# A change to a kernel

A Trainium2 kernel in raw Bass. Each change is traced through the code before it is run; then its result is given, and at the end why.

## The inputs

The reference program's inputs, by name, type and shape:

~~~text
L0_attn_x: float32 [8, 1024, 256]
L0_attn_W_dt: float32 [256, 256]
L0_attn_b_dt: float32 [256]
L0_attn_W_B: float32 [8, 256]
L0_attn_W_C: float32 [8, 256]
L0_attn_A_log: float32 [256, 8]
L0_attn_D_param: float32 [256]
L0_ffn_gate_w: float32 [15, 256]
L0_ffn_fc1_w: float32 [15, 512, 256]
L0_ffn_fc1_b: float32 [15, 512]
L0_ffn_geglu_mult: float32 [15, 256]
L0_ffn_fc2_w: float32 [15, 256, 256]
L0_ffn_fc2_b: float32 [15, 256]
L0_ffn_s_fc1_w: float32 [1024, 256]
L0_ffn_s_fc1_b: float32 [1024]
L0_ffn_s_geglu_mult: float32 [512]
L0_ffn_s_fc2_w: float32 [256, 512]
L0_ffn_s_fc2_b: float32 [256]
~~~

## The kernel

This version passes the check below. Parts that the changes do not touch are left out, as marked.

~~~python
from contextlib import ExitStack
import concourse.bass as bass
from concourse import mybir
F32 = mybir.dt.float32
I32 = mybir.dt.int32
U32 = mybir.dt.uint32
BF16 = mybir.dt.bfloat16
ALU = mybir.AluOpType
ACT = mybir.ActivationFunctionType
AX = mybir.AxisListType
ds = bass.ds
P = 128
# ... lines 13 to 19 left out
SEG = 10
TOPK = 3
SLOTS = 4
SLOTS_LOG = 2
class Memory:
    pass
def model_kernel(nc, x, W_dt_t, b_dt, W_bc_t, A_log, D_param, gate_t, fc1_t, fc1_b, mult_t, fc2_t,
                 fc2_b, s_fc1_t, s_fc1_b, s_mult, s_fc2_t, s_fc2_b, out):
    NB, T, D = x.shape
    N = A_log.shape[1]
    E, F = mult_t.shape[1], mult_t.shape[0]
    FS = s_mult.shape[0]
    TOK = NB * T
    TILES = TOK // P
    KD = D // P
    XT = TOK * TOPK // P + E
# ... lines 36 to 40 left out
    GT = 4
    GROUPS = TILES // GT
# ... lines 43 to 46 left out
    x_skip = nc.dram_tensor("x_skip", (TOK, D), F32, kind="Internal").ap()
# ... lines 48 to 54 stand in the diff
            return ctx.enter_context(nc.sbuf_tensor(name, shape, dt))
        phase_sems = []
        phase_no = [0]
        def sem(name):
# ... lines 59 to 64 stand in the diff
            if not isinstance(count, int) or count > 0:
                eng.wait_ge(signal, count)
# ... lines 67 to 87 left out
        def sems(name, n=2):
            return [sem(f"{name}{i}") for i in range(n)]
        bank = ctx.enter_context(nc.psum_tensor("bank", [P, 8, 512], F32))
        arena_x = sb("arena_x", [P, KD * TOK])
        arena_dt = sb("arena_dt", [P, KD * TOK])
        xT = arena_x[:, :].rearrange("p (k t) -> p k t", k=KD)
        dtT = arena_dt[:, :].rearrange("p (k t) -> p k t", k=KD)
        w1 = arena_dt[:, 0:KD * E * 2 * F].rearrange("p (k e f) -> p k (e f)", k=KD, e=E)
        w2 = arena_x[:, 0:KD * E * D].rearrange("p (k e f) -> p k (e f)", k=KD, e=E)
        b1 = arena_x[:, KD * E * D:KD * E * D + E * 2 * F]
        ident = sb("ident", [P, P])
        ones = sb("ones", [P, P])
        minus_half = sb("minus_half", [P, 1])
        half = sb("half", [P, 8])
        expert_no = sb("expert_no", [P, E])
        out_of_bounds = sb("out_of_bounds", [P, 1], I32)
        KS = FS // P
        GN = GT * P
# ... lines 106 to 108 left out
        def shared_expert(phase_sb, weights, g0, n, to, summed_up=None):
            sh = Memory()
            def sb(name, shape):
                return phase_sb(f"{name}_from{g0}", shape)
# ... lines 113 to 117 left out
            sglu = [sb(f"sglu{s}", [P, KS, GN]) for s in range(2)]
# ... lines 119 to 227 left out
        with ExitStack() as part:
            def sb(name, shape, dt=F32):
                return part.enter_context(nc.sbuf_tensor(name, shape, dt))
# ... lines 231 to 237 left out
            def sb(name, shape, dt=F32):
                return weights_part.enter_context(nc.sbuf_tensor(name, shape, dt))
# ... lines 240 to 245 left out
            def sb(name, shape, dt=F32):
                return load_part.enter_context(nc.sbuf_tensor(name, shape, dt))
            CH = GT * P
# ... lines 249 to 501 left out
            def sb(name, shape, dt=F32):
                return fast_part.enter_context(nc.sbuf_tensor(name, shape, dt))
# ... lines 504 to 765 left out
            with nc.If(rescaled > 0):
                nc.all_engine_barrier()
                scan_part = ExitStack()
                def sb(name, shape, dt=F32):
                    return scan_part.enter_context(nc.sbuf_tensor(name, shape, dt))
# ... lines 771 to 926 left out
                def sb(name, shape, dt=F32):
                    return turn_part.enter_context(nc.sbuf_tensor(name, shape, dt))
# ... lines 929 to 933 left out
                with nc.Block() as block:
                    @block.sync
                    def _(sp):
# ... lines 937 to 944 left out
                    def _(act):
# ... lines 946 to 950 left out
                    def _(pe):
# ... lines 952 to 959 left out
                    def _(dve):
                        def body(i):
# ... lines 962 to 964 left out
                            dve.tensor_tensor(x2[:], xs[:], bank[:, 0, 0:D], ALU.add).then_inc(x2_made, 1)
# ... lines 966 to 968 left out
        with ExitStack() as part:
# ... lines 970 to 978 stand in the diff
                              sb("sb2", [P, D]))
            sw1, sb1, sw2, sb2 = shared_weights
# ... lines 981 to 986 stand in the diff
                   for c in range(2)]
            left = KD * E * 2 * F
# ... lines 989 to 1000 left out
            best_f = [sb(f"best_f{c}", [P, GT, TOPK]) for c in range(2)]
# ... lines 1002 to 1004 left out
            CHOSEN = GT * TOPK * E
            def chosen_like(at):
                return arena_x[:, at:at + CHOSEN].rearrange("p (i k e) -> p i k e", i=GT, k=TOPK)
            chosen = [chosen_like(spare + c * CHOSEN) for c in range(2)]
            one_row = chosen_like(spare + 2 * CHOSEN)
# ... lines 1010 to 1012 left out
            taken = [arena_x[:, spare + c * GT * E:spare + (c + 1) * GT * E].rearrange("p (i e) -> p i e", i=GT)
# ... lines 1014 to 1044 stand in the diff
            st_made, ag_made, ep_made, mean_turned, rs_made, off_made, xn2_made, xn2_turned, xnT_made = [sem(n) for n in (
                "st_made", "ag_made", "ep_made", "mean_turned", "rs_made", "off_made", "xn2_made", "xn2_turned",
                "xnT_made")]
            logits_done, logitT_made, logits_turned, logits_kept, best_made, at_made, index_made = [sem(n) for n in (
                "logits_done", "logitT_made", "logits_turned", "logits_kept", "best_made", "at_made", "index_made")]
            chosen_made, taken_made, seen_made, ranked, rank_read, row_step, rows_made = [sem(n) for n in (
# ... lines 1051 to 1072 stand in the diff
                def _(sp):
# ... lines 1074 to 1088 left out
                    with nc.allow_non_contiguous_dma(reason="small constants, once"):
                        sp.dma_start(sb1[:], s_fc1_b.rearrange("(k p) -> p k", p=P)).then_inc(s_loaded, 16)
# ... lines 1091 to 1098 stand in the diff
                        for g in routed_at(q):
# ... lines 1100 to 1112 left out
                def _(pool):
                    def rstds(g):
# ... lines 1115 to 1117 left out
                        pool.tensor_scalar(rstd[c][:], meanvar[c][:, :, 1], EPS, None, ALU.add).then_inc(ep_made, 1)
# ... lines 1119 to 1121 left out
                        pool.tensor_tensor(rstd[c][:], rstd[c][:], minus_half[:].to_broadcast([P, GT]), ALU.pow)\
                            .then_inc(rs_made, 1)
# ... lines 1124 to 1166 stand in the diff
                        pe.wait_ge(xn2_made, g + 1)
# ... lines 1168 to 1180 left out
                    def turn_logits(g):
                        pe.wait_ge(logitT_made, g + 1)
                        for i in range(GT):
# ... lines 1184 to 1196 stand in the diff
                        pe.wait_ge(xnT_made, group_of[j] + 1)
# ... lines 1198 to 1207 left out
                    def fc2(j, p):
                        pe.wait_ge(glu_made, KS * (j + 1))
                        wait(pe, acc_made, 2 * j + p)
                        for i in range(2):
                            for k in range(KS):
                                last = pe.matmul(bank[:, 6, i * D:(i + 1) * D],
                                                 sglu[j % 2][:, k, (2 * p + i) * P:(2 * p + i + 1) * P], sw2[:, k, :],
                                                 start=(k == 0), stop=(k == KS - 1))
# ... lines 1216 to 1221 stand in the diff
                        for g in routed_at(q - 1):
                            logits(g)
# ... lines 1224 to 1230 stand in the diff
                            pe.wait_ge(s_scaled, 1)
                        if 0 <= q < SLOTS_ALL:
# ... lines 1233 to 1242 stand in the diff
                    w2_rows = fc2_t.rearrange("(k p) e d -> p k (e d)", p=P)
                    b1_row, b2_row = fc1_b.rearrange("e f -> (e f)"), fc2_b.rearrange("e d -> (e d)")
# ... lines 1245 to 1269 left out
                    def load_b1(m):
                        at = ds(m * B1P, B1P)
                        act.dma_start(b1[:, at], b1_row[at].partition_broadcast(P)).then_inc(w_loaded, 16)
                    act.preload_act_table_set("gelu_and_others")
                    for q in range(FIRST, LAST):
# ... lines 1275 to 1283 left out
                        for g in routed_at(q + 1):
                            normalise(g)
# ... lines 1286 to 1293 stand in the diff
                            for s in range(2):
# ... lines 1295 to 1298 left out
                        if q == turn_slot(GROUPS - 1) + 5:
                            act.wait_ge(logits_turned, GROUPS)
                            act.wait_ge(ranked, GROUPS)
                            act.wait_ge(rows_made, GROUPS)
                            load_b1(3)
                    act.preload_act_table_set("exp_and_others")
# ... lines 1305 to 1310 stand in the diff
                    def measure(g):
# ... lines 1312 to 1319 left out
                    def three_best(g):
                        dve.wait_ge(logits_turned, g + 1)
                        here = slice(g * GT, (g + 1) * GT)
# ... lines 1323 to 1332 left out
                    def choose(g):
                        s, here = g % 2, slice(g * GT, (g + 1) * GT)
                        dve.wait_ge(at_made, g + 1)
# ... lines 1336 to 1342 stand in the diff
                        dve.wait_ge(chosen_made, g + 1)
# ... lines 1344 to 1347 left out
                        for i in range(GT):
                            wait(dve, seen_made, GT * g + i)
# ... lines 1350 to 1373 stand in the diff
                        s = j % 2
# ... lines 1375 to 1377 left out
                    def add_out(j, p):
                        dve.wait_ge(bias_in, j + 1)
                        dve.wait_ge(o_done, 2 * j + p + 1)
                        dve.tensor_tensor(xm[j % 2][:, 2 * p:2 * p + 2, :], xm[j % 2][:, 2 * p:2 * p + 2, :],
                                          bank[:, 6, :].rearrange("p (i d) -> p i d", i=2), ALU.add).then_inc(acc_made, 1)
                    def scale_w2(m):
                        k, e0, e1 = m // 2, (0, EH)[m % 2], (EH, E)[m % 2]
                        rows_k = w2[:, k, :].rearrange("p (e d) -> p e d", e=E)[:, e0:e1, :]
                        dve.tensor_tensor(rows_k, rows_k, wmul[:, k, e0:e1].unsqueeze(2).to_broadcast([P, e1 - e0, D]),
                                          ALU.mult).then_inc(w_scaled, 1)
                    n = [0]
                    def table(ins):
                        ins.then_inc(table_step, 1)
# ... lines 1391 to 1398 stand in the diff
                        table(dve.tensor_tensor_scan(tiles_to[:], ones[:, 0:E], n_tiles[:], 0.0, ALU.mult, ALU.add))
# ... lines 1400 to 1415 stand in the diff
                        if q == 0:
# ... lines 1417 to 1419 left out
                        for g in routed_at(q - 2):
# ... lines 1421 to 1426 stand in the diff
                            dve.wait_ge(logits_kept, GROUPS)
                            dve.wait_ge(index_made, GROUPS)
                            dve.tensor_tensor(ek[:], all_best[:], all_best[:, :, 0:1].to_broadcast([P, TILES, TOPK]),
                                              ALU.subtract).then_inc(shift_made, 1)
                            dve.tensor_tensor(here, here, all_best[:, :, 0:1].to_broadcast([P, TILES, E]), ALU.subtract)\
                               .then_inc(shift_made, 1)
                        if 0 <= q < SLOTS_ALL:
                            glu(q)
# ... lines 1435 to 1440 stand in the diff
                            if g + 3 < GROUPS:
# ... lines 1442 to 1450 stand in the diff
                    table(dve.tensor_tensor(ek[:], ek[:], z_sum[:].unsqueeze(2).to_broadcast([P, TILES, TOPK]), ALU.mult))
                    table(dve.tensor_reduce(s_sum[:], ek[:], AX.X, ALU.add))
# ... lines 1453 to 1467 stand in the diff
            act_g = [sb(f"act_g{s}", [P, F]) for s in range(2)]
            glu = [sb(f"glu{s}", [P, F]) for s in range(2)]
            gluT = [sb(f"gluT{s}", [P, F // P, P]) for s in range(2)]
# ... lines 1471 to 1480 stand in the diff
                                          "glu_turned", "gluT_made", "ye_done", "ye_made")]
# ... lines 1482 to 1501 stand in the diff
                        pool.wait_ge(ye_made, j + 1)
# ... lines 1503 to 1509 stand in the diff
                        gather(j)
                    for j in range(XT):
# ... lines 1512 to 1516 left out
                    for c in range(NB4):
                        pool.wait_ge(ye_stored[c], 16 * (XT // NB4))
                @block.tensor
                def _(pe):
                    for s in range(2):
# ... lines 1522 to 1532 stand in the diff
# ... lines 1533 to 1561 left out
# ... lines 1562 to 1567 stand in the diff
                    for j in range(XT):
# ... lines 1569 to 1579 left out
                def _(act):
# ... lines 1581 to 1607 left out
                def _(dve):
                    dve.wait_ge(owners_turned, 1)
                    dve.tensor_scalar(exp_f[:].rearrange("o (q s) -> o s q", s=2), bank[0:1, 2:4, 0:XT // 2], float(E - 1), None,
# ... lines 1611 to 1624 stand in the diff
                        e_no = dve.value_load(tile_expert[0:1, ds(j, 1)], min_val=0, max_val=E - 1)
                        dve.wait_ge(h_done, j + 1)
                        wait(dve, glu_made, j - 1)
                        dve.tensor_tensor(hid[s][:], bank[:, 2 + s, :], b1[:, ds(e_no * (2 * F), 2 * F)],
                                          ALU.add).then_inc(hid_made, 1)
                    def gate_glu(c, j):
# ... lines 1631 to 1634 left out
                        dve.tensor_tensor(glu[s][:], hid[s][:, 0:F], act_g[s][:], ALU.mult).then_inc(glu_made, 1)
                    def take_y(c, it, j):
# ... lines 1637 to 1639 left out
# ... lines 1640 to 1645 stand in the diff
                        if not isinstance(j, int) or j + 1 < XT:
# ... lines 1647 to 1655 left out
            def sb(name, shape, dt=F32):
                return part.enter_context(nc.sbuf_tensor(name, shape, dt))
# ... lines 1658 to 1670 left out
            def place(g):
                return order.index(g)
# ... lines 1673 to 1675 left out
            with nc.Block() as block:
                @block.sync
                def _(sp):
# ... lines 1679 to 1796 left out
    shape = a["L0_attn_x"].shape
# ... lines 1798 to 1801 left out
~~~

## The check

Each version is built for the chip and then run in the instruction-level simulator with its race detector on. The run must end, and the outputs must be finite and agree with the reference within bounds. A version can fail by a data race, a semaphore race, a deadlock, NaN or inf, wrong values, a read of memory that it has not written, or a refusal by the build. The simulator fills memory that was never written with NaN and refuses most reads of bytes that still belong to an earlier tile.

## Change 1, to the kernel above

~~~diff
--- before.py
+++ after.py
@@ -48,7 +48,6 @@
     x_mid = nc.dram_tensor("x_mid", (TOK, D), F32, kind="Internal").ap()
     x_norm = nc.dram_tensor("x_norm", (TOK, D), F32, kind="Internal").ap()
     bc_rows = nc.dram_tensor("bc_rows", (2 * N, TOK), F32, kind="Internal").ap()
-    row_table = nc.dram_tensor("row_table", ((E + 1) * TILES * P, 1), F32, kind="Internal").ap()
     choice_out = nc.dram_tensor("choice_out", (TOK * SLOTS + XT * P, D), F32, kind="Internal").ap()
     with ExitStack() as ctx:
         def sb(name, shape, dt=F32):
@@ -59,6 +58,7 @@
             phase_sems.append(nc.alloc_semaphore(f"{name}_of{phase_no[0]}"))
             return phase_sems[-1]
         passed = ctx.enter_context(nc.semaphore("passed"))
+        late_loaded = ctx.enter_context(nc.semaphore("late_loaded"))
         def settle(eng):
             eng.sem_inc(passed, 1)
         def wait(eng, signal, count):
@@ -970,9 +970,8 @@
             def sb(name, shape, dt=F32):
                 return part.enter_context(nc.sbuf_tensor(name, shape, dt))
             weight = sb("weight", [P, TILES, TOPK])
-            row_i = sb("row_i", [P, TILES, TOPK], I32)
+            ids = sb("ids", [P, XT], I32)
             tile_expert = sb("tile_expert", [1, XT], I32)
-            tile_row = sb("tile_row", [P, 2], I32)
             owner = sb("owner", [P, 2])
             b2 = sb("b2", [P, E * D])
             shared_weights = (sb("sw1", [P, KD, 2 * FS]), sb("sb1", [P, 2 * KS]), sb("sw2", [P, KS, D]),
@@ -981,6 +980,8 @@
             route_part = ExitStack()
             def sb(name, shape, dt=F32):
                 return route_part.enter_context(nc.sbuf_tensor(name, shape, dt))
+            W1N, W2N = 8, 4
+            W1P, W2P, B1P = E * 2 * F // W1N, E * D // W2N, E * 2 * F // 4
             late, GD = KD * E * D, GT * D
             x2 = [arena_x[:, late + c * GD:late + (c + 1) * GD].rearrange("p (i d) -> p i d", i=GT) for c in range(4)]
             xn2 = [arena_x[:, late + (4 + c) * GD:late + (5 + c) * GD].rearrange("p (i d) -> p i d", i=GT)
@@ -1014,31 +1015,56 @@
                      for c in range(2)]
             assert spare + 2 * GT * E <= late + E * 2 * F
             seen = [sb(f"seen{c}", [P, GT, E]) for c in range(2)]
-            row_f = sb("row_f", [P, GT, E])
             picked = sb("picked", [P, GT, TOPK])
             ek = weight
             z_sum = sb("z_sum", [P, TILES])
             s_sum = z_sum
-            first_row = sb("first_row", [P, E])
-            ints = sb("ints", [P, TILES * TOPK], I32)
-            choice_i = ints[:].rearrange("p (i k) -> p i k", k=TOPK)
-            choice_all = sb("choice_all", [P, TILES, TOPK])
+            ints = sb("ints", [P, XT], I32)
+            choice_all = sb("choice_all", [P, TILES * TOPK])
             step_f = sb("step_f", [P, TILES])
             two_f = sb("two_f", [P, 2])
             counted = sb("counted", [P, E])
             n_tiles = sb("n_tiles", [P, E])
             tiles_to = sb("tiles_to", [P, E])
             past = sb("past", [P, 2, E])
-            skipped = sb("skipped", [P, 2, E])
-            tiles_ahead = sb("tiles_ahead", [P, 2])
-            tile_row_f = sb("tile_row_f", [P, 2])
             xm = [sb(f"xm{c}", [P, GT, D]) for c in range(2)]
             sgel = sb("sgel", [P, GN])
             sglu = [sb(f"sglu{c}", [P, KS, GN]) for c in range(2)]
             smul = sb("smul", [P, KS])
             wmul = sb("wmul", [P, KD, E])
-            RPP = (E + 1) * TILES // P
-            junk = sglu[1][:].rearrange("p k t -> p (k t)")[:, 0:RPP * P]
+            GK, RING_COLS = GT * TOPK, 8
+            HK, COLS = GK // 2, E * RING_COLS
+            row_i = sb("row_i", [P, GK], I32)
+            slot_block_i = sb("slot_block_i", [P, 2, GK], I32)
+            slot_block = [sb(f"slot_block{c}", [P, 2, GK]) for c in range(2)]
+            column = [sb(f"column{c}", [P, GK]) for c in range(2)]
+            room = [0]
+            def in_b2(shape, parts=P, dt=F32):
+                at, words = room[0], 1
+                for size in shape:
+                    words *= size
+                room[0] += words
+                assert room[0] <= E * D
+                return b2[0:parts, at:at + words]
+            slot_hot = [in_b2([HK, P]).rearrange("p (m c) -> p m c", m=HK) for _ in range(2)]
+            column_hot = [in_b2([HK, COLS]).rearrange("p (m c) -> p m c", m=HK) for _ in range(2)]
+            HOTS = room[0] // XT
+            tile_hot = [b2[0:COLS, (g % HOTS) * XT:(g % HOTS + 1) * XT] for g in range(GROUPS)]
+            empty, ids_f = b2[:, 0:XT], b2[:, XT:2 * XT]
+            number = in_b2([XT])
+            late_out = [in_b2([P], COLS) for _ in range(2)]
+            same_expert, lower_expert = in_b2([COLS], E), in_b2([COLS], E)
+            counts_at = in_b2([GROUPS + 1], E)
+            blocks_at = in_b2([GROUPS + 1], E)
+            first_block = in_b2([GROUPS + 1], COLS)
+            ahead_f = in_b2([GROUPS], COLS)
+            tile_of = in_b2([GROUPS], COLS)
+            ring_no = in_b2([1], COLS)
+            last_w1 = (W1N - 1) * W1P
+            ids_placed = [arena_dt[0:COLS, last_w1 + g * P:last_w1 + (g + 1) * P] for g in range(7)]
+            ids_placed += [arena_dt[0:COLS, E * 2 * F + last_w1 + g * P:E * 2 * F + last_w1 + (g + 1) * P] for g in range(7)]
+            ids_placed += late_out
+            assert len(ids_placed) == GROUPS and 7 * P <= W1P
             x2_loaded, xn2_stored, xm_loaded, stored = sems("x2_loaded", 4), sems("xn2_stored"), sems("xm_loaded"), sems("sh_stored")
             gate_loaded, s_loaded, w2_loaded, w_loaded, s_scaled, w_scaled = [sem(n) for n in (
                 "gate_loaded", "s_loaded", "w2_loaded", "w_loaded", "s_scaled", "w_scaled")]
@@ -1051,22 +1077,22 @@
                 "chosen_made", "taken_made", "seen_made", "ranked", "rank_read", "row_step", "rows_made")]
             gate_done, x_done, gelu_made, glu_made, o_done, bias_in, acc_made = [sem(n) for n in (
                 "gate_done", "x_done", "gelu_made", "glu_made", "o_done", "bias_in", "acc_made")]
-            consts_made, earlier_made, pads_made, junk_made, cleared = [sem(n) for n in (
-                "consts_made", "earlier_made", "pads_made", "junk_made", "cleared")]
-            counts_done, table_step, shift_made, exp_made = [sem(n) for n in (
-                "counts_done", "table_step", "shift_made", "exp_made")]
-            c_sent = sems("c_sent", 4)
+            consts_made, earlier_made, pads_made = [sem(n) for n in ("consts_made", "earlier_made", "pads_made")]
+            table_step, shift_made, exp_made = [sem(n) for n in ("table_step", "shift_made", "exp_made")]
+            hots_made, hots_read, out_kept = [sem(n) for n in (
+                "hots_made", "hots_read", "out_kept")]
+            blocks_made, blocks_spread, tiles_hot, tile_hot_read, ids_kept = [sem(n) for n in (
+                "blocks_made", "blocks_spread", "tiles_hot", "tile_hot_read", "ids_kept")]
             SLOTS_ALL = G1 * KS
-            FIRST, LAST = -4, SLOTS_ALL + 2
+            FIRST, LAST = -4, SLOTS_ALL + 3
             def turn_slot(g):
                 return 5 * g // 2 - 3
             def routed_at(q):
                 return [g for g in range(GROUPS) if turn_slot(g) == q]
             def last_shared_upto(g):
                 return max([j for j in range(G1) if group_of[j] <= g], default=-1)
-            W1N, W2N = 8, 4
-            W1P, W2P, B1P = E * 2 * F // W1N, E * D // W2N, E * 2 * F // 4
-            W_LOADS = W1N + W2N + 4
+            W_LOADS = W1N - 1 + 4
+            CONSTS = 14
             EH = (E + 1) // 2
             with nc.Block() as block:
                 @block.sync
@@ -1091,8 +1117,6 @@
                         sp.dma_start(smul[:], s_mult.rearrange("(k p) -> p k", p=P)).then_inc(s_loaded, 16)
                     sp.dma_start(sw2[:], s_fc2_t.rearrange("(k p) f -> p k f", p=P)).then_inc(s_loaded, 16)
                     sp.dma_start(sb2[:], s_fc2_b.partition_broadcast(P)).then_inc(s_loaded, 16)
-                    sp.wait_ge(junk_made, 1)
-                    sp.dma_start(row_table.rearrange("(p r) o -> p (r o)", p=P), junk).then_inc(cleared, 16)
                     load_xm(0)
                     load_xm(1)
                     for q in range(FIRST, LAST):
@@ -1124,43 +1148,38 @@
                         pool.wait_ge(mean_turned, g + 1)
                         pool.wait_ge(rs_made, g + 1)
                         pool.tensor_tensor(off[c][:], minus_mean[c % 2][:], rstd[c][:], ALU.mult).then_inc(off_made, 1)
-                    def scatter(g):
-                        pool.wait_ge(rows_made, g + 1)
-                        for t in range(g * GT, (g + 1) * GT):
-                            wait(pool, c_sent[t % 4], 48 * (t // 4))
-                            for k in range(TOPK):
-                                pool.indirect_dma_start(
-                                    out=row_table, out_offset=bass.IndirectOffsetOnAxis(ap=row_i[:, t, k:k + 1], axis=0),
-                                    in_=choice_all[:, t, k:k + 1], in_offset=None).then_inc(c_sent[t % 4], 16)
                     rstds(0)
                     pool.memset(earlier, 1.0).then_inc(earlier_made, 1)
-                    pool.memset(junk, float(1 << 20)).then_inc(junk_made, 1)
                     pool.wait_ge(earlier_made, 1)
                     pool.affine_select(out=earlier, in_=earlier, compare_op=ALU.is_gt, fill=0.0,
                                        base=0, pattern=[[1, P]], channel_multiplier=-1).then_inc(earlier_made, 1)
                     rstds(1)
-                    pool.iota(ints[:].rearrange("p (g i k) -> p g i k", i=GT, k=TOPK),
-                              pattern=[[SLOTS * GT * P, GROUPS], [SLOTS, GT], [1, TOPK]], base=0,
-                              channel_multiplier=SLOTS * GT).then_inc(consts_made, 1)
-                    pool.wait_ge(consts_made, 1)
-                    pool.tensor_copy(choice_all[:], choice_i).then_inc(consts_made, 1)
-                    pool.wait_ge(consts_made, 2)
-                    pool.iota(ints[:, 0:TILES], pattern=[[P, TILES]], base=0, channel_multiplier=0).then_inc(consts_made, 1)
-                    pool.wait_ge(consts_made, 3)
-                    pool.tensor_copy(step_f[:], ints[:, 0:TILES]).then_inc(consts_made, 1)
-                    pool.wait_ge(consts_made, 4)
-                    pool.iota(ints[:, 0:2], pattern=[[1, 2]], base=0, channel_multiplier=2).then_inc(consts_made, 1)
-                    pool.wait_ge(consts_made, 5)
-                    pool.tensor_copy(two_f[:], ints[:, 0:2]).then_inc(consts_made, 1)
+                    made = [0]
+                    def const(ins):
+                        ins.then_inc(consts_made, 1)
+                        made[0] += 1
+                        pool.wait_ge(consts_made, made[0])
+                    const(pool.iota(ints[:, 0:TILES * TOPK].rearrange("p (g i k) -> p g i k", i=GT, k=TOPK),
+                                    pattern=[[SLOTS * GT * P, GROUPS], [SLOTS, GT], [1, TOPK]], base=1,
+                                    channel_multiplier=SLOTS * GT))
+                    const(pool.tensor_copy(choice_all[:], ints[:, 0:TILES * TOPK]))
+                    const(pool.iota(ints[:], pattern=[[1, XT]], base=0, channel_multiplier=0))
+                    const(pool.tensor_copy(number, ints[:]))
+                    const(pool.iota(ints[:, 0:TILES], pattern=[[P, TILES]], base=0, channel_multiplier=0))
+                    const(pool.tensor_copy(step_f[:], ints[:, 0:TILES]))
                     rstds(2)
-                    pool.wait_ge(consts_made, 6)
-                    pool.wait_ge(cleared, 16)
+                    const(pool.iota(ints[:, 0:2], pattern=[[1, 2]], base=0, channel_multiplier=2))
+                    const(pool.tensor_copy(two_f[:], ints[:, 0:2]))
+                    const(pool.iota(ints[0:E, 0:COLS], pattern=[[1, E], [0, RING_COLS]], base=0, channel_multiplier=-1))
+                    const(pool.tensor_copy(same_expert, ints[0:E, 0:COLS]))
+                    const(pool.tensor_scalar(lower_expert, same_expert, 0.0, None, ALU.is_gt))
+                    const(pool.tensor_scalar(same_expert, same_expert, 0.0, None, ALU.is_equal))
+                    const(pool.iota(ints[0:COLS, 0:1], pattern=[[0, 1]], base=TILES, channel_multiplier=1))
+                    const(pool.tensor_copy(ring_no, ints[0:COLS, 0:1]))
+                    assert made[0] == CONSTS
                     for g in range(GROUPS):
                         if g + 3 < GROUPS:
                             rstds(g + 3)
-                        scatter(g)
-                    for c in range(4):
-                        pool.wait_ge(c_sent[c], 48 * (TILES // 4))
                 @block.tensor
                 def _(pe):
                     def turn(g):
@@ -1184,13 +1203,27 @@
                             last = pe.transpose(bank[:, 3, i * (E + 1):i * (E + 1) + E], logitT[:, i * P:(i + 1) * P],
                                                 ident[0:E, 0:E])
                         last.then_inc(logits_turned, 1)
-                    def rank(g):
+                    def rank(g, n_placed):
                         pe.wait_ge(seen_made, GT * (g + 1))
                         wait(pe, rank_read, g)
+                        wait(pe, out_kept, n_placed)
+                        pe.matmul(bank[0:E, 7, 64 + g:65 + g], seen[g % 2][:, 0, :], ones[:, 0:1], start=True, stop=True)
+                        if g == GROUPS - 1:
+                            pe.matmul(bank[0:E, 7, 65 + g:66 + g], seen[0][:, 0, :], ones[:, 0:1], start=True, stop=True)
+                            pe.matmul(bank[:, 7, 96:96 + E], ones[:], seen[0][:, 0, :], start=True, stop=True)
                         pe.matmul(bank[:, 7, 0:GT * E], earlier, taken[g % 2].rearrange("p i e -> p (i e)"),
                                   start=True, stop=False)
                         pe.matmul(bank[:, 7, 0:GT * E], ones[:], seen[g % 2][:].rearrange("p i e -> p (i e)"),
                                   start=False, stop=True).then_inc(ranked, 1)
+                    def place(g, n_ranked):
+                        wait(pe, rank_read, n_ranked)
+                        wait(pe, out_kept, g)
+                        for h in range(2):
+                            pe.wait_ge(hots_made, 2 * g + h + 1)
+                            for m in range(HK):
+                                last = pe.matmul(bank[0:COLS, 7, P:2 * P], column_hot[h][:, m, :], slot_hot[h][:, m, :],
+                                                 start=(h == 0 and m == 0), stop=(h == 1 and m == HK - 1))
+                            last.then_inc(hots_read, 1)
                     def fc1(q):
                         j, i = q // KS, q % KS
                         xT_j = xnT[group_of[j] % 4]
@@ -1216,6 +1249,7 @@
                         last.then_inc(o_done, 1)
                     pe.wait_ge(gate_loaded, 16)
                     pe.wait_ge(earlier_made, 2)
+                    n_ranked, n_placed = 0, 0
                     for q in range(FIRST, LAST):
                         for g in routed_at(q):
                             turn(g)
@@ -1224,7 +1258,11 @@
                         for g in routed_at(q - 2):
                             turn_logits(g)
                         for g in routed_at(q - 4):
-                            rank(g)
+                            rank(g, n_placed)
+                            n_ranked += 1
+                        for g in routed_at(q - 8):
+                            place(g, n_ranked)
+                            n_placed += 1
                         j, i = q // KS, q % KS
                         if q == 0:
                             pe.wait_ge(s_loaded, 80)
@@ -1233,10 +1271,15 @@
                             fc1(q)
                         if j >= 1 and i < 2:
                             fc2(j - 1, i)
-                        if turn_slot(GROUPS - 1) + 5 == q:
-                            pe.wait_ge(rank_read, GROUPS)
-                            pe.matmul(bank[:, 7, 64:64 + E], ones[:], seen[0][:, 0, :], start=True, stop=True)\
-                              .then_inc(counts_done, 1)
+                    pe.wait_ge(blocks_made, 1)
+                    pe.matmul(bank[0:COLS, 3, 0:GROUPS], same_expert, blocks_at[:, 0:GROUPS], start=True, stop=True)
+                    pe.matmul(bank[0:COLS, 3, GROUPS:GROUPS + 1], lower_expert, blocks_at[:, GROUPS:GROUPS + 1], start=True,
+                              stop=True).then_inc(blocks_spread, 1)
+                    pe.wait_ge(out_kept, GROUPS)
+                    for g in range(GROUPS):
+                        pe.wait_ge(tiles_hot, g + 1)
+                        pe.matmul(bank[:, 5, 0:XT], ids_placed[g], tile_hot[g], start=(g == 0), stop=(g == GROUPS - 1))\
+                          .then_inc(tile_hot_read, 1)
                 @block.scalar
                 def _(act):
                     w1_rows = fc1_t.rearrange("(k p) e f -> p k (e f)", p=P)
@@ -1286,8 +1329,7 @@
                         if q % 2 == 1 and 0 < q < 2 * W2N:
                             at = ds(q // 2 * W2P, W2P)
                             act.dma_start(w2[:, :, at], w2_rows[:, :, at]).then_inc(w2_loaded, 16)
-                            act.dma_start(b2[:, at], b2_row[at].partition_broadcast(P)).then_inc(w_loaded, 16)
-                        if q % 2 == 1 and 2 * W2N < q < 2 * W2N + 2 * W1N:
+                        if q % 2 == 1 and 2 * W2N < q < 2 * W2N + 2 * (W1N - 1):
                             at = ds((q // 2 - W2N) * W1P, W1P)
                             act.dma_start(w1[:, :, at], w1_rows[:, :, at]).then_inc(w_loaded, 16)
                         if q == turn_slot(GROUPS - 1) + 2:
@@ -1305,6 +1347,11 @@
                     act.wait_ge(shift_made, 2)
                     act.activation(all_logits[:, :, 0:E], all_logits[:, :, 0:E], ACT.Exp).then_inc(exp_made, 1)
                     act.activation(ek[:], ek[:], ACT.Exp).then_inc(exp_made, 1)
+                    act.wait_ge(tile_hot_read, GROUPS)
+                    at = ds(last_w1, W1P)
+                    act.dma_start(w1[:, :, at], w1_rows[:, :, at]).then_inc(late_loaded, 16)
+                    act.wait_ge(ids_kept, 1)
+                    act.dma_start(b2[:], b2_row.partition_broadcast(P)).then_inc(late_loaded, 16)
                     act.wait_ge(w_loaded, 16 * W_LOADS)
                 @block.vector
                 def _(dve):
@@ -1336,7 +1383,7 @@
                         dve.tensor_copy(all_best[:, here, :], best[s][:, :, 0:TOPK])
                         dve.tensor_copy(best_f[s][:], best_at[s][:, :, 0:TOPK]).then_inc(index_made, 1)
                         dve.wait_ge(index_made, g + 1)
-                        wait(dve, row_step, 2 * (g - 1))
+                        wait(dve, row_step, 5 * (g - 1))
                         dve.tensor_tensor(
                             chosen[s], expert_no[:].unsqueeze(1).unsqueeze(2).to_broadcast([P, GT, TOPK, E]),
                             best_f[s][:].unsqueeze(3).to_broadcast([P, GT, TOPK, E]), ALU.is_equal).then_inc(chosen_made, 1)
@@ -1350,24 +1397,50 @@
                             onto = seen[s][:, i + 1, :] if i + 1 < GT else seen[1 - s][:, 0, :]
                             dve.tensor_tensor(onto, seen[s][:, i, :], taken[s][:, i, :], ALU.add).then_inc(seen_made, 1)
                     def rows(g):
-                        s, here = g % 2, slice(g * GT, (g + 1) * GT)
+                        s = g % 2
                         dve.wait_ge(ranked, g + 1)
-                        dve.tensor_tensor(row_f[:], bank[:, 7, 0:GT * E].rearrange("p (i e) -> p i e", e=E),
-                                          first_row[:].unsqueeze(1).to_broadcast([P, GT, E]), ALU.add).then_inc(rank_read, 1)
-                        dve.wait_ge(rank_read, g + 1)
-                        dve.tensor_tensor(one_row, chosen[s], row_f[:].unsqueeze(2).to_broadcast([P, GT, TOPK, E]),
-                                          ALU.mult).then_inc(row_step, 1)
-                        dve.wait_ge(row_step, 2 * g + 1)
+                        dve.tensor_tensor(one_row, chosen[s],
+                                          bank[:, 7, 0:GT * E].rearrange("p (i e) -> p i e", e=E).unsqueeze(2)
+                                          .to_broadcast([P, GT, TOPK, E]), ALU.mult).then_inc(row_step, 1)
+                        if g == GROUPS - 1:
+                            dve.tensor_copy(counted[:], bank[:, 7, 96:96 + E])
+                            dve.tensor_scalar(counts_at[:, GROUPS:GROUPS + 1], bank[0:E, 7, 65 + g:66 + g], float(P - 1), None,
+                                              ALU.add)
+                        dve.tensor_copy(counts_at[:, g:g + 1], bank[0:E, 7, 64 + g:65 + g]).then_inc(rank_read, 1)
+                        dve.wait_ge(row_step, 5 * g + 1)
                         dve.tensor_reduce(picked[:], one_row, AX.X, ALU.add).then_inc(row_step, 1)
-                        dve.wait_ge(row_step, 2 * g + 2)
-                        dve.tensor_copy(row_i[:, here, :], picked[:]).then_inc(rows_made, 1)
+                        dve.wait_ge(row_step, 5 * g + 2)
+                        dve.tensor_copy(row_i[:], picked[:].rearrange("p i k -> p (i k)")).then_inc(row_step, 1)
+                        dve.wait_ge(row_step, 5 * g + 3)
+                        dve.tensor_scalar(slot_block_i[:, 0, :], row_i[:], P - 1, None, ALU.bitwise_and)
+                        dve.tensor_scalar(slot_block_i[:, 1, :], row_i[:], 7, RING_COLS - 1, ALU.logical_shift_right,
+                                          ALU.bitwise_and).then_inc(row_step, 1)
+                        dve.wait_ge(row_step, 5 * g + 4)
+                        dve.tensor_copy(slot_block[s][:], slot_block_i[:]).then_inc(row_step, 1)
+                        dve.wait_ge(row_step, 5 * g + 5)
+                        dve.scalar_tensor_tensor(column[s][:], best_f[s][:].rearrange("p i k -> p (i k)"), float(RING_COLS),
+                                                 slot_block[s][:, 1, :], ALU.mult, ALU.add).then_inc(rows_made, 1)
+                    def hots(g, h):
+                        dve.wait_ge(rows_made, g + 1)
+                        wait(dve, hots_read, 2 * g + h - 1)
+                        if g == 0:
+                            dve.wait_ge(consts_made, 4)
+                        for m in range(HK):
+                            at = h * HK + m
+                            dve.tensor_scalar(slot_hot[h][:, m, :], number[:, 0:P], slot_block[g % 2][:, 0, at:at + 1],
+                                              choice_all[:, g * GK + at:g * GK + at + 1], ALU.is_equal, ALU.mult)
+                        dve.tensor_tensor(
+                            column_hot[h], number[:, 0:COLS].unsqueeze(1).to_broadcast([P, HK, COLS]),
+                            column[g % 2][:, h * HK:(h + 1) * HK].unsqueeze(2).to_broadcast([P, HK, COLS]), ALU.is_equal)\
+                            .then_inc(hots_made, 1)
+                    def keep_out(g):
+                        dve.wait_ge(hots_read, 2 * g + 2)
+                        dve.tensor_copy(ids_placed[g], bank[0:COLS, 7, P:2 * P]).then_inc(out_kept, 1)
                     def glu(q):
                         j, i = q // KS, q % KS
                         dve.wait_ge(x_done, q + 1)
                         dve.wait_ge(gelu_made, q + 1)
                         wait(dve, o_done, 2 * (j - 1))
-                        if q == KS:
-                            dve.wait_ge(cleared, 16)
                         dve.scalar_tensor_tensor(sglu[j % 2][:, i, :], bank[:, 1, :], sb1[:, i:i + 1], sgel[:],
                                                  ALU.add, ALU.mult).then_inc(glu_made, 1)
                     def add_bias(j):
@@ -1391,8 +1464,6 @@
                         n[0] += 1
                         dve.wait_ge(table_step, n[0])
                     def tile_table():
-                        dve.wait_ge(counts_done, 1)
-                        table(dve.tensor_copy(counted[:], bank[:, 7, 64:64 + E]))
                         table(dve.tensor_tensor(over, counted[:].unsqueeze(2).to_broadcast([P, E, TILES]),
                                                 step_f[:].unsqueeze(1).to_broadcast([P, E, TILES]), ALU.is_gt))
                         table(dve.tensor_reduce(n_tiles[:], over, AX.X, ALU.add))
@@ -1400,16 +1471,35 @@
                         table(dve.tensor_tensor(past[:], two_f[:].unsqueeze(2).to_broadcast([P, 2, E]),
                                                 tiles_to[:].unsqueeze(1).to_broadcast([P, 2, E]), ALU.is_ge))
                         table(dve.tensor_reduce(owner[:], past[:], AX.X, ALU.add))
-                        table(dve.tensor_tensor(skipped[:], past[:], n_tiles[:].unsqueeze(1).to_broadcast([P, 2, E]), ALU.mult))
-                        table(dve.tensor_reduce(tiles_ahead[:], skipped[:], AX.X, ALU.add))
-                        table(dve.scalar_tensor_tensor(tile_row_f[:], owner[:], float(TILES), two_f[:], ALU.mult, ALU.add))
-                        table(dve.tensor_tensor(tile_row_f[:], tile_row_f[:], tiles_ahead[:], ALU.subtract))
-                        table(dve.tensor_copy(tile_row[:], tile_row_f[:]))
+                    def blocks():
+                        counts_i = ints[0:E, 0:GROUPS + 1]
+                        table(dve.tensor_copy(counts_i, counts_at))
+                        table(dve.tensor_scalar(counts_i, counts_i, 7, None, ALU.logical_shift_right))
+                        dve.tensor_copy(blocks_at, counts_i).then_inc(blocks_made, 1)
+                    def tiles_of_blocks():
+                        ahead_i = ints[0:COLS, 0:GROUPS]
+                        dve.wait_ge(blocks_spread, 1)
+                        table(dve.tensor_copy(first_block, bank[0:COLS, 3, 0:GROUPS + 1]))
+                        table(dve.tensor_scalar(ahead_f, first_block[:, 0:GROUPS], -1.0, ring_no, ALU.mult, ALU.add))
+                        table(dve.tensor_copy(ahead_i, ahead_f))
+                        table(dve.tensor_scalar(ahead_i, ahead_i, RING_COLS - 1, None, ALU.bitwise_and))
+                        table(dve.tensor_copy(ahead_f, ahead_i))
+                        table(dve.scalar_tensor_tensor(tile_of, ahead_f, first_block[:, GROUPS:GROUPS + 1],
+                                                       first_block[:, 0:GROUPS], ALU.add, ALU.add))
+                        dve.wait_ge(hots_read, 2 * GROUPS)
+                        for g in range(GROUPS):
+                            wait(dve, tile_hot_read, g - HOTS + 1)
+                            dve.tensor_scalar(tile_hot[g], number[0:COLS, :], tile_of[:, g:g + 1], None, ALU.is_equal)\
+                               .then_inc(tiles_hot, 1)
+                    def read_ids():
+                        dve.wait_ge(tile_hot_read, GROUPS)
+                        table(dve.tensor_scalar(empty, bank[:, 5, 0:XT], 0.0, float(1 << 20), ALU.is_equal, ALU.mult))
+                        table(dve.scalar_tensor_tensor(ids_f, bank[:, 5, 0:XT], -1.0, empty, ALU.add, ALU.add))
+                        dve.tensor_copy(ids[:], ids_f).then_inc(ids_kept, 1)
                     measure(0)
                     dve.memset(all_logits, -3.0e38).then_inc(pads_made, 1)
                     dve.memset(seen[0][:, 0, :], 0.0).then_inc(pads_made, 1)
-                    dve.tensor_scalar(first_row[:], expert_no[:], float(TILES * P), None, ALU.mult).then_inc(pads_made, 1)
-                    dve.wait_ge(pads_made, 3)
+                    dve.wait_ge(pads_made, 2)
                     measure(1)
                     measure(2)
                     for q in range(FIRST, LAST):
@@ -1421,6 +1511,8 @@
                             three_best(g)
                         for g in routed_at(q - 4):
                             rows(g)
+                        for g in routed_at(q - 8):
+                            keep_out(g)
                         j, i = q // KS, q % KS
                         if q == SLOTS_ALL:
                             here = all_logits[:, :, 0:E]
@@ -1435,6 +1527,8 @@
                         if j >= 1 and i < 2:
                             add_out(j - 1, i)
                         if q == SLOTS_ALL:
+                            dve.wait_ge(consts_made, CONSTS)
+                            blocks()
                             tile_table()
                         for g in routed_at(q - 2):
                             choose(g)
@@ -1442,9 +1536,13 @@
                                 measure(g + 3)
                         if i == 3 and 0 <= j < G1:
                             add_bias(j)
+                        for h in range(2):
+                            for g in routed_at(q - 6 - h):
+                                hots(g, h)
                         if q in (22, 25, 28, 31):
                             dve.wait_ge(w2_loaded, 16 * (1 + W2N))
                             scale_w2((q - 22) // 3)
+                    tiles_of_blocks()
                     dve.wait_ge(exp_made, 2)
                     table(dve.tensor_reduce(z_sum[:], all_logits[:, :, 0:E], AX.X, ALU.add))
                     table(dve.reciprocal(z_sum[:], z_sum[:]))
@@ -1453,15 +1551,14 @@
                     table(dve.tensor_scalar(s_sum[:], s_sum[:], 1e-20, None, ALU.add))
                     table(dve.reciprocal(s_sum[:], s_sum[:]))
                     table(dve.tensor_tensor(weight[:], ek[:], s_sum[:].unsqueeze(2).to_broadcast([P, TILES, TOPK]), ALU.mult))
+                    read_ids()
             route_part.close()
             end_phase()
             exp_part = ExitStack()
             def sb(name, shape, dt=F32):
                 return exp_part.enter_context(nc.sbuf_tensor(name, shape, dt))
             NB4 = 8
-            row_ids = sb("row_ids", [XT // 2, 2, P])
-            ids = sb("ids", [P, 2, XT // 2], I32)
-            tokens = sb("tokens", [P, 2, XT // 2], I32)
+            tokens = sb("tokens", [P, XT], I32)
             xg = [sb(f"xg{c}", [P, D]) for c in range(NB4)]
             xgT = [sb(f"xgT{s}", [P, KD, P]) for s in range(2)]
             hid = [sb(f"hid{s}", [P, 2 * F]) for s in range(2)]
@@ -1471,10 +1568,10 @@
             ye = [sb(f"ye{c}", [P, D]) for c in range(NB4)]
             exp_f = sb("exp_f", [1, XT])
             owners_turned = sem("owners_turned")
-            spare_ids = sb("spare_ids", [P, 2, XT // 2], I32)
+            spare_ids = sb("spare_ids", [P, XT], I32)
             spare_made = sem("spare_made")
             expert_step = sem("expert_step")
-            ids_loaded, ids_turned, ids_made = sem("ids_loaded"), sem("ids_turned"), sem("ids_made")
+            ids_made = sem("ids_made")
             xg_loaded, ye_stored = sems("xg_loaded", NB4), sems("ye_stored", NB4)
             (xg_turned, xgT_made, h_done, hid_made, gelu_made, glu_made, glu_turned, gluT_made, y_done,
              ye_made) = [sem(n) for n in ("xg_turned", "xgT_made", "h_done", "hid_made", "gelu_made", "glu_made",
@@ -1482,20 +1579,16 @@
             with nc.Block() as block:
                 @block.gpsimd
                 def _(pool):
-                    for s in range(2):
-                        pool.indirect_dma_start(
-                            out=row_ids[:, s, :], out_offset=None, in_=row_table.rearrange("(r p) o -> r (p o)", p=P),
-                            in_offset=bass.IndirectOffsetOnAxis(ap=tile_row[0:XT // 2, s:s + 1], axis=0)).then_inc(ids_loaded, 16)
-                    pool.iota(spare_ids[:], pattern=[[P, 2], [2 * P, XT // 2]], base=SLOTS * TOK, channel_multiplier=1)\
+                    pool.iota(spare_ids[:], pattern=[[P, XT]], base=SLOTS * TOK, channel_multiplier=1)\
                         .then_inc(spare_made, 1)
-                    pool.wait_ge(ids_made, 4)
+                    pool.wait_ge(ids_made, 3)
                     def gather(j):
                         c = j % NB4
                         wait(pool, xg_turned, j - NB4 + 1)
                         wait(pool, xg_loaded[c], 16 * (j // NB4))
                         pool.indirect_dma_start(
                             out=xg[c][:], out_offset=None, in_=x_norm,
-                            in_offset=bass.IndirectOffsetOnAxis(ap=tokens[:, j % 2, j // 2:j // 2 + 1], axis=0))\
+                            in_offset=bass.IndirectOffsetOnAxis(ap=tokens[:, j:j + 1], axis=0))\
                             .then_inc(xg_loaded[c], 16)
                     def scatter(j):
                         c = j % NB4
@@ -1503,7 +1596,7 @@
                         wait(pool, ye_stored[c], 16 * (j // NB4))
                         pool.indirect_dma_start(
                             out=choice_out,
-                            out_offset=bass.IndirectOffsetOnAxis(ap=ids[:, j % 2, j // 2:j // 2 + 1], axis=0),
+                            out_offset=bass.IndirectOffsetOnAxis(ap=ids[:, j:j + 1], axis=0),
                             in_=ye[c][:], in_offset=None).then_inc(ye_stored[c], 16)
                     AHEAD = NB4 - 2
                     for j in range(AHEAD):
@@ -1522,11 +1615,6 @@
                         last = pe.matmul(bank[0:1, 2 + s, 0:XT // 2], owner[0:XT // 2, s:s + 1],
                                          ident[0:XT // 2, 0:XT // 2], start=True, stop=True)
                     last.then_inc(owners_turned, 1)
-                    pe.wait_ge(ids_loaded, 32)
-                    for s in range(2):
-                        last = pe.transpose(bank[:, s, 0:XT // 2], row_ids[:, s, :], ident[0:XT // 2, 0:XT // 2])
-                    last.then_inc(ids_turned, 1)
-                    pe.wait_ge(ids_made, 1)
                     def turn_x(c, it, j):
                         s = c % 2
                         pe.wait_ge(xg_loaded[c % NB4], 16 * (it + 1))
@@ -1562,6 +1650,7 @@
                     turn_x(0, 0, 0)
                     turn_x(1, 0, 1)
                     pe.wait_ge(expert_step, 2)
+                    pe.wait_ge(late_loaded, 32)
                     e_of = {0: expert_of(0)}
                     fc1(0, 0, e_of[0])
                     e_of[1] = expert_of(1)
@@ -1611,14 +1700,11 @@
                                       ALU.min).then_inc(expert_step, 1)
                     dve.wait_ge(expert_step, 1)
                     dve.tensor_copy(tile_expert[:], exp_f[:]).then_inc(expert_step, 1)
-                    dve.wait_ge(ids_turned, 1)
-                    dve.tensor_copy(ids[:], bank[:, 0:2, 0:XT // 2]).then_inc(ids_made, 1)
-                    dve.wait_ge(ids_made, 1)
                     dve.wait_ge(spare_made, 1)
                     dve.tensor_tensor(ids[:], ids[:], spare_ids[:], ALU.min).then_inc(ids_made, 1)
+                    dve.wait_ge(ids_made, 1)
+                    dve.tensor_scalar(tokens[:], ids[:], SLOTS_LOG, None, ALU.logical_shift_right).then_inc(ids_made, 1)
                     dve.wait_ge(ids_made, 2)
-                    dve.tensor_scalar(tokens[:], ids[:], SLOTS_LOG, None, ALU.logical_shift_right).then_inc(ids_made, 1)
-                    dve.wait_ge(ids_made, 3)
                     dve.tensor_scalar(tokens[:], tokens[:], TOK - 1, None, ALU.min).then_inc(ids_made, 1)
                     def add_bias(c, j):
                         s = c % 2
@@ -1640,6 +1726,7 @@
                         dve.tensor_tensor(ye[c % NB4][:], bank[:, 6 + c % 2, 0:D], b2[:, ds(e_no * D, D)], ALU.add)\
                            .then_inc(ye_made, 1)
                     dve.wait_ge(expert_step, 2)
+                    dve.wait_ge(late_loaded, 32)
                     add_bias(0, 0)
                     gate_glu(0, 0)
                     def step(it, c, j):
~~~

### Trace

1. The hunks in order.
   - `row_table` goes; `late_loaded`, a semaphore outside the phases, comes.
   - `row_i`/`tile_row` go from `part`; `ids` [P, XT] I32 comes.
   - `W1N..B1P` move up.
   - Scratch views are cut from `b2` (`in_b2`) and from the last w1 slice of `arena_dt` (`ids_placed`).
   - Semaphores: `hots_*`, `out_kept`, `blocks_*`, `tiles_hot`, `tile_hot_read`, `ids_kept`. `LAST` is +3, `W_LOADS` is 11, `CONSTS` is 14.
   - SP loses the clear; Pool loses the scatters and gains 14 constants.
   - PE: `rank` gains count matmuls (bank 7); `place` is new (bank 7, columns 128-255); the tail uses banks 3 and 5.
   - ACT loads b2 and the last w1 slice late.
   - DVE gets new `rows`, `hots`, `keep_out`, `blocks`, `tiles_of_blocks`, `read_ids`.
   - Expert phase: `ids` arrives ready, `ids_made` ends at 3, and PE and DVE wait `late_loaded` 32.

2. Sizes. `len(ids_placed) == GROUPS` gives 7+7+2 = 16 groups, so TILES = 64. The k=1 views and `scale_w2` fit KD = 2. `turn_slot(15)` is 75//2-3 = 34, so place(15) is at q = 42. With KS = 4 and SLOTS_ALL = 40, `LAST` = 43 just reaches it. Line 36 on is left out, so XT is not fixed. With E = 15, D = 256, XT = 208, `in_b2` takes 1536 + 1440 + 208 + 256 + 240 + 34 + 17 + 32 + 1 = 3764 of 3840 words. HOTS is 2976//208 = 14, and 14*208 = 2912 stays under `number`.

3. Pool constants. `const` counts choice 2, number 4, step 6, two 8, same 10, `lower_expert` 11, same in place 12, ring 14. Each waits for its predecessor, so reuse of `ints` is ordered. `lower_expert` reads the differences before `same_expert` is overwritten. `hots(0, 0)` waits 4, which covers `choice_all` and `number`; `blocks()` follows the wait for 14. PE reads `same_expert` after `blocks_made`, hence after 14 too.

4. Does `rows` count its steps rightly? The increments of `row_step` are one_row, picked, row_i, the second slot_block_i, slot_block: five, matching 5g+1 to 5g+5. `choose(g)` waits 5(g-1), meaning rows(g-2) finished with `chosen[s]`. `slot_block[s]` is rewritten at turn(g)+4, two groups later; hots of g-2 end at turn(g-2)+7 = turn(g)+2, earlier on the same queue, and DVE's wait for `row_step` 5g+4 before the rewrite covers them.

5. Bank 7, PE against DVE. The rank write waits `rank_read` g and `out_kept` n_placed; place waits `rank_read` n_ranked and `out_kept` g. `rank_read` sits on the last bank-7 read of `rows`, and ScalarE/VectorE queues are strict FIFO by the Trainium skill, so one_row and `counted` precede it. At q = 5: turns are -3, -1, 2, 4, so place(0) runs with no rank; at q = 8, rank(3) then place(1). Rank(3) waits `out_kept` 1, given at DVE slot 5; place(1) waits `rank_read` 4, given by rows(3), ahead of keep_out(1) in slot 8. No cycle there.

6. Do two accumulation groups mix in bank 7? The Trainium skill's PSUM page states that a first matmul clears the bits, not the data, of the bank in the quadrants written. The count matmuls are complete singles and come before the `earlier`/`ones` pair. A place runs 12 matmuls without another group between. The cleared bits therefore cost nothing; counts at columns 64+g, 80 and 96 keep their data until read.

7. The hot buffers. hots(g, 0) waits 2g-1, the read of half 0 of g-1; hots(g, 1) waits 2g. For g = 1, h = 0 at q = 5 this needs the first half of place(0), which needs only hots made at q = 3. At q = 42 place(15) needs `hots_made` 32, made at q = 40 and 41. The order of increments cannot swap, because turns differ by two or three, so only one half is made per slot.

8. Values. Slot is row & 127; ring column is (row >> 7) & 7. A group has 512 tokens, each naming an expert at most once, so its rows span at most five blocks, under eight. `ring_no` is 64+8e+r; minus first_block and masked by 7 it gives (r - first) mod 8, non-negative as first is at most 64. Adding `first` and the tiles of lower experts (column 16, from (count+127)>>7) gives the tile. Choice values start at 1, so a zero means empty: -1 + 2^20, later cut by `spare_ids`. All numbers stay below 2^24.

9. Tail. `blocks` at q = 40 reads `counts_at`, finished by rows(15) at 38. Bank 3 is written after `blocks_made`; DVE had waited `logits_kept` GROUPS before it. Bank 5's earlier users are left out, so nothing is concluded from them. `tile_hot` overlays the hot buffers after `hots_read` 32; g = 14 waits `tile_hot_read` 1, and PE reaches that after `out_kept` 16, which DVE gave before leaving the loop. `empty` and `ids_f` overlay slots 0 and 1 only after all 16 reads. No circular wait appears; ACT's exponentials come before its wait on `tile_hot_read`.

10. Late loads. Can the last w1 slice land on `ids_placed` still in use? `act.wait_ge(tile_hot_read, GROUPS)` stands first. The early loads now cover q = 9..21 odd, chunks 0 to 6, and 7 + 4 matches `W_LOADS`. b2 is filled after `ids_kept`, DVE's last use of the scratch. Both DMAs add to 32, the only value waited for, so no partial count is trusted. PE waits it before fc1, DVE before add_bias; `late_loaded` is not among the phase semaphores.

11. Removed waits. `cleared` guarded junk in `sglu[1]`, which is gone. PE's `ids_made` 1 guarded the read of banks 0 and 1 by the old ids copy, also gone. `load_b1(3)` waits `rows_made`, which now follows DVE's reads of `chosen` and `one_row` in arena_x; hots read only `sb` tiles and b2.

12. Operand legality. The two pointer scalars in `hots` are both fp32; bitwise operations act on int32; `one_row` has one PSUM input. The 2-D `ints[0:E, 0:COLS]` under a two-dimension iota pattern matches in count; the Trainium skill does not say whether shapes must match.

13. Weighing. No fault is found on the printed lines. The riskiest new access is scratch in w1 and b2 memory against the late loads, closed by `act.wait_ge(tile_hot_read, GROUPS)`, `act.wait_ge(ids_kept, 1)` and the waits for `late_loaded` 32. The forecast is a pass, with doubt left for bank 5's unseen users and the iota form.

Verdict before the run: it passes the check (chance of passing: 77 in 100).

### Result

The version passed the check. It also gave the right result on a Trainium2 chip.

## Why change 1 passed

A near version deadlocked:

~~~text
DeadlockException: Deadlock detected!
simulate(): machine quiescent with 13 timeline(s) still parked — deadlock:
  Core 0: PL waits for DVE, DVE waits for PL.
  The program has branches, so an instruction said to be still to come may never run.
  Core 0: PL is stuck at I-7619 (TensorScalarPtr, kernel.py:1142): ag_made_of4 (Sem119) is 1 and must be >= 2. DVE I-9353 (BNStatsAggregate, kernel.py:1365) would add 1, but comes 8 instructions after I-9344, where DVE is stuck; 14 more instructions would add to it.
  Core 0: DVE is stuck at I-9344 (EventSemaphore, just before kernel.py:1361): consts_made_of4 (Sem148) is 0 and must be >= 4. PL I-7626 (Iota, kernel.py:1162) would add
~~~

From that version to this one:

~~~diff
--- before.py
+++ after.py
@@ -1424,4 +1424,6 @@
                         dve.wait_ge(rows_made, g + 1)
                         wait(dve, hots_read, 2 * g + h - 1)
+                        if g == 0:
+                            dve.wait_ge(consts_made, 4)
                         for m in range(HK):
                             at = h * HK + m
@@ -1499,5 +1501,4 @@
                     dve.memset(seen[0][:, 0, :], 0.0).then_inc(pads_made, 1)
                     dve.wait_ge(pads_made, 2)
-                    dve.wait_ge(consts_made, 4)
                     measure(1)
                     measure(2)
~~~

The place where this could most easily have broken is the start-up order between Pool and DVE. Pool runs `rstds(1)` before its first `const(...)`, and the message shows the instruction stuck there waiting for `ag_made` to reach 2. Only DVE's `measure(1)` supplies that. Constants 1 to 4 then give `consts_made` 4, and `rstds(2)` comes only after constant 6.

The near version put `dve.wait_ge(consts_made, 4)` between `pads_made` and `measure(1)`. Its message names both sides of the cycle: Pool holds at `ag_made` 1 of 2, and DVE holds at `consts_made` 0 of 4, with the needed aggregate 8 instructions behind its own wait.

In this version the wait stands in `hots` under `if g == 0:`. DVE first reaches it at q = 3, since turn_slot(0) is -3 and half 0 is made six slots later. By then `measure(0)`, `measure(1)` and `measure(2)` have been issued, so Pool can pass `rstds(1)` and reach constant 4. The wait still stands before the first read of `number` and `choice_all`. The later wait for `CONSTS` at `SLOTS_ALL` is also after `measure(2)`, which `rstds(2)` needs.

The rule comes from code and message: a wait must not precede, on its own engine, work that the awaited increments depend on.

The trace in hindsight. The forecast was right, but its reasons miss the main risk. Step 3 came nearest: it found that `hots(0, 0)` waits 4 and covers the reads, yet never set that wait against `rstds(1)` and `measure(1)`.

Step 5 is false at "at q = 8, rank(3) then place(1)". place(1) runs at -1 + 8 = 7 and waits `rank_read` 3, not 4; keep_out(1) is in slot 7. rank(3) at q = 8 waits `out_kept` 2, not 1.

Step 1 says that Pool gains 14 constants; six of the 14 steps stood there before, so eight are new.

Step 2 assumes values of SLOTS_ALL and XT that the printed lines do not fix. The printed formula gives 192 + 15 = 207 for E = 15, but `exp_f` is split in two by `s=2`, so XT must be even; the left-out lines 36 to 40 may round it up, and 208 is not shown to be wrong.

The pass settles that the build takes the iota form and that bank 5's use ran clean; the chip run gave the right result.

To carry over. When a change adds a wait on another engine's start-up constants, list what that engine waits for before making them, and check that the waiting engine issues that work before the new wait.
